# A change to a kernel

A Trainium2 kernel in raw Bass. Each change is traced through the code before it is run; then its result is given, and at the end why.

## The inputs

From the reference program:

~~~python
kernel_name = 'mk_xattn_ffn_d2_seqx_r8_b44a02'
~~~

The reference program's inputs, by name, type and shape:

~~~text
x: float32 [64, 64, 128]
ctx_1024: float32 [64, 64, 128]
mask_1x1xSxS2_ik0: int32 [1, 1, 64, 64]
mask_BxSxS2_ik1: int32 [64, 64, 64]
L0_xattn_w_q: float32 [128, 128]
L0_xattn_w_k: float32 [128, 128]
L0_xattn_w_v: float32 [128, 128]
L0_xattn_w_o: float32 [128, 128]
L0_ffn_w_router: float32 [8, 128]
L0_ffn_w1: float32 [128, 2048]
L0_ffn_w2: float32 [2048, 128]
L1_xattn_wq_kernel: float32 [128, 128]
L1_xattn_wq_bias: float32 [128]
L1_xattn_wk_kernel: float32 [128, 128]
L1_xattn_wk_bias: float32 [128]
L1_xattn_wv_kernel: float32 [128, 128]
L1_xattn_wv_bias: float32 [128]
L1_xattn_wo_kernel: float32 [128, 128]
L1_xattn_wo_bias: float32 [128]
L1_ffn_router_w: float32 [8, 128]
L1_ffn_w1: float32 [8, 128, 512]
L1_ffn_w2: float32 [8, 512, 128]
~~~

## The kernel

This version passes the check below. Parts that the changes do not touch are left out, as marked.

~~~python
import numpy as np
import concourse.bass as bass
from concourse import mybir
from contextlib import ExitStack
F32, F16, BF16 = mybir.dt.float32, mybir.dt.float16, mybir.dt.bfloat16
I32, U32 = mybir.dt.int32, mybir.dt.uint32
ALU, ACT, AX = mybir.AluOpType, mybir.ActivationFunctionType, mybir.AxisListType
B, S, D, H = 64, 64, 128, 16
HD = D // H
P = 128
T = B * S
NT = T // P
SB = 4
ST_TOK = SB * S
STEPS = B // SB
PAIRS = SB // 2
# ... lines 17 to 22 stand in the diff
SLOT_TILES = 72
FU = 8
ROW = D + 2
YROWS = 2 * T
LN_UP = 512.0
W_UP = 2.0 ** 13
DOWN = 2.0 ** -21
# ... lines 30 to 32 left out
        self.sem, self.per = sem, per
    def after(self, n, k=None):
        return n * self.per + (self.per if k is None else k)
def build(nc, a, out):
    ctx = ExitStack()
    with ctx:
        def sb(name, shape, dt=F32):
            return ctx.enter_context(nc.sbuf_tensor(name, shape, dt))
        def ps(name):
            return ctx.enter_context(nc.psum_tensor(name, [P, 512], F32))
        def sem(name):
            return ctx.enter_context(nc.semaphore(name))
        def signal(name, per=1):
            return Signal(sem(name), per)
# ... lines 47 to 49 left out
        rows = sb("rows", [P, NT, ROW])
# ... lines 51 to 54 left out
        ident = cst[:, 0:P]
        headmask = cst[:, P:P + 4]
# ... lines 57 to 61 left out
        upper_b = cstb[:, P:2 * P]
        ones_b = cstb[:, 2 * P:3 * P]
# ... lines 64 to 71 stand in the diff
        w1 = [[sb(f"w1{l}{s}", [P, E * FF[l]], F16) for s in range(2)] for l in range(2)]
        w2 = [[sb(f"w2{l}{s}", [P, E * FT[l] * D], F16) for s in range(2)] for l in range(2)]
        rt_f = sb("rt_f", [P, 2, E])
        NCOL = 19
        amax = sb("amax", [P, NCOL])
        pw = sb("pw", [P, NCOL])
# ... lines 78 to 85 stand in the diff
        biasn0 = sb("biasn0", [P, S], BF16)
        biast0 = sb("biast0", [S, S], BF16)
# ... lines 88 to 93 left out
        half = sb("half", [P, 2])
        xn = sb("xn", [P, 2, D])
# ... lines 96 to 102 stand in the diff
        v_hi = [sb(f"v_hi{p}", [P, SB, HP, 2, HD + 1], F16) for p in range(2)]
        v_lo = [sb(f"v_lo{p}", [P, SB, HP, 2, HD + 1], F16) for p in range(2)]
        nmax = sb("nmax", [P, PAIRS, H])
        nm1 = sb("nm1", [P, PAIRS, H])
        nm3 = sb("nm3", [P, PAIRS, 3, H], BF16)
        nmt = sb("nmt", [3 * H, ST_TOK], BF16)
        p_f = sb("p_f", [P, HP, ST_TOK])
# ... lines 110 to 112 left out
        bias_row, brow_t = p_rows[:, 0:4], p_rows[:, 4:8]
        brow_parts = [p_rows[:, 8:12], p_rows[:, 12:16], p_rows[:, 8:12]]
        p_hi = sb("p_hi", [P, HP, ST_TOK], F16)
        p_lo = sb("p_lo", [P, HP, ST_TOK], F16)
        rden = sb("rden", [P, PAIRS, H])
        o = sb("o", [P, PAIRS, D])
        o_hi = sb("o_hi", [P, ST_TOK], F16)
        o_lo = sb("o_lo", [P, ST_TOK], F16)
        r_hi = sb("r_hi", [P, ST_TOK], F16)
        r_lo = sb("r_lo", [P, ST_TOK], F16)
        top8 = sb("top8", [P, 2, E])
        top8i = sb("top8i", [P, 2, E], U32)
# ... lines 125 to 144 left out
        h_lo = [p_lo[:, 2 * p:2 * p + 2, :].rearrange("p h t -> p (h t)") for p in range(2)]
        ys = [p_f[:, 4 + p // 2, (p % 2) * D:(p % 2 + 1) * D] for p in range(FU)]
        dst = sb("dst", [P, FU], U32)
# ... lines 148 to 154 stand in the diff
        N_FFW = 5
        ld_ffw = [sem(f"ld_ffw{i}") for i in range(N_FFW)]
# ... lines 157 to 162 left out
        ln1 = signal("ln1", 7)
        rs1 = signal("rs1")
# ... lines 165 to 175 stand in the diff
        vl = signal("vl", 2)
        s_mm = signal("s_mm", 4)
        mx = signal("mx", 4)
        nms = signal("nms", 4)
        nt_mm = signal("nt_mm")
        nt_ev = signal("nt_ev")
        st_mm = signal("st_mm", 4)
# ... lines 183 to 189 stand in the diff
        oo_mm = signal("oo_mm")
        xr = signal("xr")
        ln2 = signal("ln2", 7)
        rs2 = signal("rs2")
        kept = signal("kept")
        kept2 = signal("kept2", 2)
        rt_mm = signal("rt_mm")
        rt_hi = signal("rt_hi")
        rt_lo = signal("rt_lo")
        lg_mm = signal("lg_mm")
        top = signal("top", 4)
# ... lines 201 to 219 left out
        CTX, WQ, WK, WV, WO, WR, W1, W2 = 0, (1, 8), (2, 9), (3, 10), (4, 11), (5, 12), (6, 13), (7, 14)
        BQ, BK, BV, BO = 15, 16, 17, 18
        ESC, KAPV, OSC, RSC, GSC, HS, YSC, BKS, BQS, BOS = range(10)
# ... lines 223 to 232 left out
        def wait_step(eng, sig, l, j, k=None):
            if isinstance(j, int):
                j = min(j, STEPS - 1)
                if l * STEPS + j < 0:
                    return
            eng.wait_ge(sig.sem, sig.after(l * STEPS + j, k))
        def apart(eng):
            eng.sem_inc(passed, 1)
# ... lines 241 to 248 left out
        def in_range(j):
            return not isinstance(j, int) or 0 <= j < STEPS
# ... lines 251 to 253 left out
        def prologue_sync(sp):
# ... lines 255 to 261 left out
            sp.dma_start(stage[:, 2048:4096].rearrange("p (k d) -> p k d", d=D), w_dram[0, "w2"]).then_inc(ld_ffw[1], 16)
            sp.wait_ge(pre_dve, mark["stage_used0"])
            sp.dma_start(stage[:, :].rearrange("p (e h) -> p e h", e=E), w_dram[1, "w1"]).then_inc(ld_ffw[2], 16)
            sp.wait_ge(pre_dve, mark["stage_used1"])
            sp.dma_start(stage[:, :].rearrange("p (k d) -> p k d", d=D), w_dram[1, "w2"]).then_inc(ld_ffw[3], 16)
# ... lines 267 to 272 left out
        def prologue_act_loads(act):
            act.dma_start(cst[:, :], a["const_f32"]).then_inc(ld["cst"], 16)
            act.dma_start(cst_f, a["const_tables"]).then_inc(ld["cst"], 16)
            for i, k in enumerate(("bq", "bk", "bv", "bo")):
                act.dma_start(bias_col[:, i:i + 1], a[k].rearrange("(p a) -> p a", a=1)).then_inc(ld["bias"], 16)
                for r in range(3):
                    act.dma_start(bias_row[r:r + 1, i, :], a[k].rearrange("(a n) -> a n", a=1)).then_inc(ld["bias"], 16)
# ... lines 280 to 284 left out
        def scales(c, cols):
# ... lines 286 to 295 left out
            c(nc.vector.tensor_scalar(scl[:, lo:hi], scl[:, lo:hi], W_UP, None, ALU.mult))
            c.wait()
        ATTN_W = [(w, l, n + 4 * l, c) for l in range(2) for n, (w, c) in enumerate(((wq, WQ), (wk, WK), (wv, WV), (wo, WO)))]
# ... lines 299 to 313 stand in the diff
            c(nc.vector.memset(half[:, :], -0.5))
            c(nc.vector.memset(bv_col[:, :], 0.0))
# ... lines 316 to 327 left out
            dve.wait_ge(ld["bias"], 16 * 16)
# ... lines 329 to 331 left out
            dve.wait_ge(ld["ctx"], 16)
# ... lines 333 to 343 left out
            for n, (w, l, m, col) in enumerate(ATTN_W):
                dve.wait_ge(pre_act, NT // 4 + n + 1)
                hi, src = dst_src(w, l, 0, m)
                lo, _ = dst_src(w, l, 1, m)
                c(nc.vector.scalar_tensor_tensor(out=lo, in0=src, scalar=scl[:, col[l]:col[l] + 1], in1=hi,
                                                 op0=ALU.mult, op1=ALU.subtract))
            for l in range(2):
                dve.wait_ge(pre_act, NT // 4 + 8 + l + 1)
# ... lines 352 to 362 stand in the diff
                def product(k, xs_, f, l=l):
                    c(nc.vector.tensor_tensor(col(k), xs_[0], xs_[1], ALU.mult))
# ... lines 365 to 375 left out
                c(nc.vector.tensor_scalar(col(RSC), pc["r"], 1.0 / (LN_UP * W_UP), None, ALU.mult))
                product(BKS, [sc_["c"], sc_["k"]], 1.0)
                c(nc.vector.tensor_scalar(col(BQS), sc_["q"], LN_UP, None, ALU.mult))
# ... lines 379 to 416 stand in the diff
            c.wait()
            mark["attn_ready"] = c.n
# ... lines 419 to 476 left out
        def prologue_pe(pe):
            pe.wait_ge(ld["ctx"], 16)
            pe.wait_ge(ld["cst"], 32)
            for u in range(NT // 4):
# ... lines 481 to 484 left out
                last.then_inc(pre_pe, 1)
            pe.wait_ge(pre_dve, mark["biasn0"])
            nc.tensor.transpose(W[0][0:S, 0:S // 2].bitcast(BF16), biasn0[0:S, :], ident_b[0:S, 0:S]).then_inc(pre_pe, 1)
            pe.wait_ge(pre_dve, mark["biasn1"])
            for u in range(NT // 8):
                if u >= 2:
                    pe.wait_ge(pre_act, NT // 4 + 10 + 4 + 1 + u - 1)
                for t in range(8):
                    last = nc.tensor.transpose(W[1 + u % 2][0:S, t * S:(t + 1) * S].bitcast(BF16), biasn1[:, 8 * u + t, :], ident_b)
                last.then_inc(pre_pe, 1)
# ... lines 495 to 498 left out
        def attn_pe(pe, l):
            def scores(j, p):
                for u in range(4):
                    pair, hf_ = u // 2, u % 2
                    bank = SC[u % 2]
# ... lines 504 to 513 stand in the diff
                    for gl in range(2):
                        g = 2 * hf_ + gl
                        for b2 in range(2):
                            b = 2 * pair + b2
                            last = nc.tensor.matmul(
                                bank[b2 * S:(b2 + 1) * S, gl * 256:(gl + 1) * 256].rearrange("p (h k) -> p h k", k=S),
                                kq[p][:, g, ST_TOK + b * S:ST_TOK + (b + 1) * S],
                                kbd[p][:, g, b], start=False, stop=True, skip_group_check=True)
                    last.then_inc(s_mm.sem, 1)
            def transposed_scores(j, p, u):
                bank = SCT[u % 2]
                if u >= 2:
                    wait_step(pe, ex, l, j, 2 * (u - 1))
                else:
                    wait_step(pe, ex, l, j - 1, 2 * (u + 3))
                if u == 0:
                    wait_step(pe, nt_ev, l, j)
                if l == 0:
                    msk = biast0[:, :].unsqueeze(1).to_broadcast([S, 2 * SB, S])
                    o_ = bank[:, :].rearrange("p (r q) -> p r q", q=S)
                else:
                    msk = biast1[:, bass.ds(j * ST_TOK, ST_TOK)].unsqueeze(1).to_broadcast([S, 2, ST_TOK])
                    o_ = bank[:, :].rearrange("p (r q) -> p r q", r=2)
                apart(pe)
                nc.tensor.matmul(o_, dup_b, msk, start=True, stop=True)
                for v in range(2):
                    hp = 2 * u + v
                    g, hh = hp // 2, hp % 2
                    for b in range(SB):
                        nc.tensor.matmul(bank[:, v * ST_TOK + b * S:v * ST_TOK + (b + 1) * S],
                                         kbd[p][:, g, b, 2 * hh:2 * hh + 2].rearrange("p h k -> p (h k)"),
                                         kq[p][:, g, ST_TOK + b * S:ST_TOK + (b + 1) * S], start=False, stop=True,
                                         skip_group_check=True)
                    last = nc.tensor.matmul(bank[:, v * ST_TOK:(v + 1) * ST_TOK], sel_b[:, hp, :], nmt[:, :],
# ... lines 548 to 566 stand in the diff
                    last = nc.tensor.transpose(bank[:, t * P:(t + 1) * P], src(t), ident)
                last.then_inc(sig.sem, 1)
            def proj(out_, pairs_):
                for k, (lhs, rhs) in enumerate(pairs_):
# ... lines 571 to 708 stand in the diff
                apart(dve)
                for t in range(2):
                    nc.vector.bn_stats(stat[:, which, t, :], src(t)).then_inc(sig.sem, 1)
                for t in range(2):
                    dve.wait_ge(sig.sem, sig.after(l * STEPS + j, t + 1))
                    apart(dve)
                    nc.vector.bn_aggr(mv[:, which, t, :], stat[:, which, t, :]).then_inc(sig.sem, 1)
                dve.wait_ge(sig.sem, sig.after(l * STEPS + j, 4))
                nc.vector.tensor_scalar(ve[:, which, :], mv[:, which, :, 1], 1e-5, None, ALU.add).then_inc(sig.sem, 1)
            def norm(sig, rsig, which, src, dst_, l_, j):
                wait_step(dve, rsig, l, j)
                for t in range(2):
                    nc.vector.tensor_scalar(dst_(t), src(t), mv[:, which, t, 0:1], rs[:, which, t:t + 1],
                                            ALU.subtract, ALU.mult).then_inc(sig.sem, 1)
            def ln1_stats(j):
                stats(ln1, 0, lambda t: x[:, j * PAIRS + t, :], l, j)
            def ln1_norm(j):
                wait_step(dve, xt_mm, l, j - 1)
# ... lines 727 to 736 stand in the diff
                                                SC[u % 2][:, :].rearrange("p (h k) -> p h k", k=S), AX.X, ALU.max,
                                                negate=True).then_inc(mx.sem, 1)
                    wait_step(dve, mx, l, j)
                    wait_step(dve, nt_mm, l, j - 1)
                    nc.vector.tensor_copy(nm3[:, :, 0, :], nmax[:, :, :]).then_inc(nms.sem, 1)
                    wait_step(dve, nms, l, j, 1)
                    nc.vector.tensor_tensor(nm1[:, :, :], nmax[:, :, :], nm3[:, :, 0, :], ALU.subtract).then_inc(nms.sem, 1)
                    wait_step(dve, nms, l, j, 2)
# ... lines 745 to 814 stand in the diff
        def attn_pool(pool, l):
            def power(which, lsig, rsig, j):
                wait_step(pool, lsig, l, j, 5)
                nc.gpsimd.tensor_tensor(rs[:, which, :], ve[:, which, :], half[:, :], ALU.pow).then_inc(rsig.sem, 1)
# ... lines 819 to 841 stand in the diff
            def step(ins):
                c(ins)
# ... lines 844 to 913 left out
        LAG_G, LAG_H, LAG_D, LAG_Y = 2, 3, 4, 5
        def tiles(eng, body, before=None):
# ... lines 916 to 1167 left out
~~~

## The check

Each version is built for the chip and then run in the instruction-level simulator with its race detector on. The run must end, and the outputs must be finite and agree with the reference within bounds. A version can fail by a data race, a semaphore race, a deadlock, NaN or inf, wrong values, a read of memory that it has not written, or a refusal by the build. The simulator fills memory that was never written with NaN and refuses most reads of bytes that still belong to an earlier tile. The race detector takes semaphore waits and drains, with what follows from them, as order. Queue order serves between TensorE's matmuls and transposes, except in the row-tile case below; on another engine it does not order a compute instruction's write after an earlier compute instruction's read, whatever the distance. It also counts as data races, when nothing orders them, two engines on one PSUM bank and 32-partition quadrant, reads included; two matmuls from different row tiles of one tiling mode into one bank and quadrant; and two Pool instructions in which different Q7 cores both read or both write the same 16 partitions, the cores being counted from each operand's start partition. A wait on an engine's compute instruction covers its earlier compute instructions. Most reads of SBUF or PSUM bytes last written under another tensor's name are refused, padding included.

## Change 1, to the kernel above

~~~diff
--- before.py
+++ after.py
@@ -17,6 +17,7 @@
 G = 4
 HPG = H // G
 HP = H // 2
+STACK = 4
 E = 8
 FF = (256, 512)
 FT = tuple(f // P for f in FF)
@@ -64,8 +65,8 @@
         dup_b = cstb[0:S, 3 * P:4 * P]
         sel_b = cstb[0:3 * H, 5 * P:].rearrange("r (h m) -> r h m", h=HP)
         stage = sb("stage", [P, 4096])
-        wq = [[sb(f"wq{l}{s}", [P, G, 4, 32], F16) for s in range(2)] for l in range(2)]
-        wk = [[sb(f"wk{l}{s}", [P, G, 4, 32], F16) for s in range(2)] for l in range(2)]
+        wq = [[sb(f"wq{l}{s}", [P, D], F16) for s in range(2)] for l in range(2)]
+        wk = [[sb(f"wk{l}{s}", [P, D], F16) for s in range(2)] for l in range(2)]
         wv = [[sb(f"wv{l}{s}", [P, D], F16) for s in range(2)] for l in range(2)]
         wo = [[sb(f"wo{l}{s}", [P, D], F16) for s in range(2)] for l in range(2)]
         wr = [[sb(f"wr{l}{s}", [P, E], F16) for s in range(2)] for l in range(2)]
@@ -78,8 +79,7 @@
         scl = sb("scl", [P, NCOL])
         der = sb("der", [P, 2, 12])
         bias_col = sb("bias_col", [P, 4])
-        bstk = sb("bstk", [3, 2, G, 4, 32], BF16)
-        bo_b = sb("bo_b", [3, D], BF16)
+        bias3 = sb("bias3", [3, 3, D], BF16)
         bv_col = sb("bv_col", [P, 2])
         mask0 = sb("mask0", [P, S], I32)
         mask1 = stage[:, 0:NT * S].bitcast(I32)
@@ -96,7 +96,9 @@
         xn2 = sb("xn2", [P, 2, D])
         x_hi = sb("x_hi", [P, ST_TOK], F16)
         x_lo = sb("x_lo", [P, ST_TOK], F16)
+        nat = sb("nat", [P, 2, 2 * ST_TOK], F16)
         kq = [sb(f"kq{p}", [P, G, 2 * ST_TOK], F16) for p in range(2)]
+        pick = sb("pick", [P, 4, G, STACK, 32], F16)
         kbd = [sb(f"kbd{p}", [P, G, SB, HPG, S], F16) for p in range(2)]
         cd_hi = sb("cd_hi", [P, SB, 2, S], F16)
         cd_lo = sb("cd_lo", [P, SB, 2, S], F16)
@@ -148,7 +150,8 @@
         YT = 4
         yb = [stage[:, p * 2 * YT * D:(p + 1) * 2 * YT * D].rearrange("p (t k d) -> p t k d", k=2, d=D) for p in range(2)]
         fill = stage[:, 2048:2048 + ROW]
-        W = [ps(f"W{i}") for i in range(4)]
+        W01 = ctx.enter_context(nc.psum_tensor("W01", [P, 1024], F32))
+        W = [W01[:, 0:512], W01[:, 512:1024], ps("W2"), ps("W3")]
         SC = [ps(f"SC{i}") for i in range(2)]
         SCT = [ps(f"SCT{i}") for i in range(2)]
         ld = {k: sem("ld_" + k) for k in ("ctx", "x", "cst", "attn", "bias", "m0", "m1")}
@@ -165,11 +168,13 @@
         xt_mm = signal("xt_mm")
         xt_hi = signal("xt_hi")
         xt_lo = signal("xt_lo")
-        kq_mm = signal("kq_mm", G)
-        kq_hi = signal("kq_hi", G)
-        kq_lo = signal("kq_lo", 2 * G)
+        kq_mm = signal("kq_mm")
+        kq_hi = signal("kq_hi")
+        kq_lo = signal("kq_lo")
+        sk_mm = signal("sk_mm", G)
+        sk_ev = signal("sk_ev", G)
         kb_v = signal("kb_v", 3 * G)
-        kb_a = signal("kb_a", G)
+        kb_p = signal("kb_p", G)
         cdup = signal("cdup", 2)
         v_mm = signal("v_mm")
         vh = signal("vh", 2)
@@ -183,7 +188,7 @@
         ex = signal("ex", 8)
         pl = signal("pl", 4)
         pv_mm = signal("pv_mm")
-        pvn = signal("pvn", 2)
+        pvn = signal("pvn", 4)
         ot_mm = signal("ot_mm")
         ot_hi = signal("ot_hi")
         ot_lo = signal("ot_lo")
@@ -299,15 +304,10 @@
         FFW = [(w1, 0, W1, 0, 2048), (w2, 0, W2, 2048, 4096), (w1, 1, W1, 0, 4096), (w2, 1, W2, 0, 4096)]
         def dst_src(w, l, s, n):
             src = attn_f[:, n, :]
-            if w in (wq, wk):
-                return w[l][s][:, :, 0, :], src.rearrange("p (g c) -> p g c", g=G)
             return w[l][s][:, :], src
         def prologue_dve(dve):
             c = Chain(dve, pre_dve)
-            for l in range(2):
-                for s in range(2):
-                    c(nc.vector.memset(wq[l][s][:, :, :, :], 0.0))
-                    c(nc.vector.memset(wk[l][s][:, :, :, :], 0.0))
+            c(nc.vector.memset(pick[:, :, :, :, :], 0.0))
             for p in range(2):
                 c(nc.vector.memset(v_hi[p][:, :, :, :, :], 0.0))
                 c(nc.vector.memset(v_lo[p][:, :, :, :, :], 0.0))
@@ -352,11 +352,10 @@
                 c(nc.vector.scalar_tensor_tensor(out=wr[l][1][:, :], in0=rt_f[:, l, :], scalar=scl[:, WR[l]:WR[l] + 1],
                                                  in1=wr[l][0][:, :], op0=ALU.mult, op1=ALU.subtract))
             c.wait()
-            for l in range(2):
-                for s in range(2):
-                    for w in (wq, wk):
-                        for r in (1, 2):
-                            c(nc.vector.tensor_copy(w[l][s][:, :, r, :], w[l][s][:, :, 0, :]))
+            eye = ident.rearrange("p (g x) -> p g x", g=G)
+            for b_, blocks in enumerate(((0, 1), (2,), (0, 2), (1,))):
+                for k in blocks:
+                    c(nc.vector.tensor_copy(pick[:, b_, :, k, :], eye))
             for l in range(2):
                 def col(k, l=l):
                     return der[:, l, k:k + 1]
@@ -379,38 +378,26 @@
                 product(BOS, [col(KAPV), sc_["o"]], 1.0)
             c(nc.vector.tensor_tensor(bv_col[:, 1:2], bias_col[:, 2:3], der[:, 1, KAPV:KAPV + 1], ALU.mult))
             dve.wait_ge(ld["cst"], 32)
-            for i, k in ((0, BQS), (1, BKS), (3, BOS)):
-                c(nc.vector.tensor_scalar(brow_parts[0][:, i, :], bias_row[:, i, :], der[0:3, 1, k:k + 1], None, ALU.mult))
+            for n, (i, k) in enumerate(((0, BQS), (1, BKS), (3, BOS))):
+                dstb, t3 = bias3[:, n, :], brow_t[:, i, :]
+                part = brow_parts[0][:, i, :]
+                c(nc.vector.tensor_scalar(part, bias_row[:, i, :], der[0:3, 1, k:k + 1], None, ALU.mult))
                 c.wait()
-                part = brow_parts[0][:, i, :]
                 for r in range(3):
-                    dstb = bo_b[:, :] if i == 3 else bstk[:, i, :, 3, :]
-                    c(nc.vector.tensor_copy(dstb, part if i == 3 else part.rearrange("p (g c) -> p g c", g=G)))
+                    c(nc.vector.tensor_copy(dstb, part))
                     c.wait()
                     if r == 0:
-                        c(nc.vector.tensor_scalar(brow_t[:, i, :], dstb if i == 3 else dstb, ident[0:3, 0:1], None, ALU.mult)
-                          if i == 3 else nc.vector.tensor_scalar(brow_t[:, i, :].rearrange("p (g c) -> p g c", g=G), dstb,
-                                                                 ident[0:3, 0:1], None, ALU.mult))
+                        c(nc.vector.tensor_scalar(t3, dstb, ident[0:3, 0:1], None, ALU.mult))
                     else:
-                        t3 = brow_t[:, i, :] if i == 3 else brow_t[:, i, :].rearrange("p (g c) -> p g c", g=G)
                         c(nc.vector.scalar_tensor_tensor(out=t3, in0=dstb, scalar=ident[0:3, r:r + 1], in1=t3,
                                                          op0=ALU.mult, op1=ALU.add))
                     c.wait()
                     if r < 2:
                         nxt = brow_parts[r + 1][:, i, :]
-                        if i == 3:
-                            c(nc.vector.tensor_tensor(nxt, part, dstb, ALU.subtract))
-                        else:
-                            c(nc.vector.tensor_tensor(nxt.rearrange("p (g c) -> p g c", g=G), part.rearrange("p (g c) -> p g c", g=G),
-                                                      dstb, ALU.subtract))
+                        c(nc.vector.tensor_tensor(nxt, part, dstb, ALU.subtract))
                         c.wait()
                         part = nxt
-                if i == 3:
-                    c(nc.vector.tensor_copy(bo_b[:, :], brow_t[:, i, :]))
-                else:
-                    c(nc.vector.memset(bstk[:, i, :, 3, :], 0.0))
-                    for r in range(3):
-                        c(nc.vector.tensor_copy(bstk[:, i, :, r, :], brow_t[:, i, :].rearrange("p (g c) -> p g c", g=G)))
+                c(nc.vector.tensor_copy(dstb, t3))
             dve.wait_ge(ld["m0"], 32)
             c(nc.vector.tensor_scalar(biasn0[:, :], mask0[:, :], 0.0, MASKED, ALU.is_equal, ALU.mult))
             mark["biasn0"] = c.n
@@ -504,10 +491,10 @@
                     if u >= 2:
                         wait_step(pe, mx, l, j, u - 1)
                     else:
-                        wait_step(pe, mx, l, j - 1, u + 3)
+                        wait_step(pe, sk_ev, l, j, u + 3)
                     if u == 0:
                         wait_step(pe, kb_v, l, j)
-                        wait_step(pe, kb_a, l, j)
+                        wait_step(pe, kb_p, l, j)
                     msk = biasn0[:, :] if l == 0 else biasn1[:, j * PAIRS + pair, :]
                     nc.tensor.matmul(bank[:, :].rearrange("p (h k) -> p h k", k=S), ident_b,
                                      msk.unsqueeze(1).to_broadcast([P, 8, S]), start=True, stop=True)
@@ -548,19 +535,19 @@
                                             start=False, stop=True, skip_group_check=True)
                 last.then_inc(st_mm.sem, 1)
             def weigh(j, p):
-                wait_step(pe, kq_lo, l, j + 1, 2 * G)
                 wait_step(pe, pl, l, j)
-                wait_step(pe, vh, l, j)
                 wait_step(pe, vl, l, j)
+                wait_step(pe, vl, l, j + 1)
+                wait_step(pe, top, l, j - 2)
                 for pair in range(PAIRS):
-                    for b2 in range(2):
-                        b = 2 * pair + b2
-                        for hp in range(HP):
-                            o_ = W[0][b2 * S:(b2 + 1) * S, pair * 144 + hp * 18:pair * 144 + (hp + 1) * 18]
-                            q_ = slice(b * S, (b + 1) * S)
-                            nc.tensor.matmul(o_, p_hi[:, hp, q_], v_hi[p][:, b, hp].rearrange("p a c -> p (a c)"), start=True, stop=False)
-                            nc.tensor.matmul(o_, p_hi[:, hp, q_], v_lo[p][:, b, hp].rearrange("p a c -> p (a c)"), start=False, stop=False)
-                            last = nc.tensor.matmul(o_, p_lo[:, hp, q_], v_hi[p][:, b, hp].rearrange("p a c -> p (a c)"), start=False, stop=True)
+                    for hp in range(HP):
+                        o_ = W[pair][:, 0:288].rearrange("p (b w) -> p b w", b=2)[:, :, hp * 18:(hp + 1) * 18]
+                        q_ = slice(pair * P, (pair + 1) * P)
+                        ph, plo = p_hi[:, hp, q_], p_lo[:, hp, q_]
+                        vh_, vl_ = (v_[p][:, 2 * pair:2 * pair + 2, hp].rearrange("p b a c -> p b (a c)") for v_ in (v_hi, v_lo))
+                        nc.tensor.matmul(o_, ph, vh_, start=True, stop=False)
+                        nc.tensor.matmul(o_, ph, vl_, start=False, stop=False)
+                        last = nc.tensor.matmul(o_, plo, vh_, start=False, stop=True)
                 last.then_inc(pv_mm.sem, 1)
             def transposes(bank, src, sig, n=2):
                 for t in range(n):
@@ -571,138 +558,155 @@
                     last = nc.tensor.matmul(out_, lhs, rhs, start=(k == 0), stop=(k == len(pairs_) - 1))
                 return last
             ones3 = ones_b[0:3, :].unsqueeze(1).to_broadcast([3, 2, P])
-            def kq_unit(j, p, g, bank):
+            def keys_queries(j):
                 c_hi, c_lo = ctx_hi[:, bass.ds(j * ST_TOK, ST_TOK)], ctx_lo[:, bass.ds(j * ST_TOK, ST_TOK)]
                 for w, o0, r_hi_, r_lo_, bi in ((wk, 0, c_hi, c_lo, 1), (wq, ST_TOK, x_hi[:, :], x_lo[:, :], 0)):
-                    w_hi, w_lo = (w[l][s][:, g].rearrange("p r c -> p (r c)") for s in range(2))
-                    ops = [(w_hi, r_hi_), (w_hi, r_lo_), (w_lo, r_hi_)]
-                    last = proj(bank[:, o0:o0 + ST_TOK], ops)
+                    w_hi, w_lo = w[l][0][:, :], w[l][1][:, :]
+                    last = proj(W[2][:, o0:o0 + ST_TOK], [(w_hi, r_hi_), (w_hi, r_lo_), (w_lo, r_hi_)])
                     if l == 1:
-                        last = nc.tensor.matmul(bank[:, o0:o0 + ST_TOK].rearrange("p (a b) -> p a b", a=2),
-                                                bstk[:, bi, g].rearrange("p r c -> p (r c)"), ones3,
-                                                start=False, stop=True, skip_group_check=True)
+                        last = nc.tensor.matmul(W[2][:, o0:o0 + ST_TOK].rearrange("p (a b) -> p a b", a=2),
+                                                bias3[:, bi, :], ones3, start=False, stop=True, skip_group_check=True)
                 last.then_inc(kq_mm.sem, 1)
+            def stack(j, g):
+                if g == 0:
+                    wait_step(pe, kq_lo, l, j)
+                if g >= 2:
+                    wait_step(pe, sk_ev, l, j, g - 1)
+                else:
+                    wait_step(pe, mx, l, j - 1, g + 3)
+                for w in range(2):
+                    o_ = SC[g % 2][:, w * ST_TOK:(w + 1) * ST_TOK]
+                    last = proj(o_, [(pick[:, 2 * w + s_, g].rearrange("p k x -> p (k x)"), nat[:, s_, w * ST_TOK:(w + 1) * ST_TOK])
+                                     for s_ in range(2)])
+                last.then_inc(sk_mm.sem, 1)
             def body(i, p):
                 q = 1 - p
-                if in_range(i - 1):
-                    scores(i - 1, q)
+                if in_range(i):
+                    wait_step(pe, ln1, l, i)
+                    wait_step(pe, kq_lo, l, i - 1)
+                    transposes(W[2], lambda t: xn[:, t, :], xt_mm)
                 if in_range(i - 2):
                     weigh(i - 2, p)
-                if in_range(i):
-                    wait_step(pe, ln1, l, i)
-                    wait_step(pe, vl, l, i - 1)
-                    transposes(W[1], lambda t: xn[:, t, :], xt_mm)
-                if in_range(i - 3):
-                    j = i - 3
-                    wait_step(pe, ln2, l, j)
-                    wait_step(pe, top, l, j - 1)
-                    transposes(W[2], lambda t: xn2[:, t, :], rt_mm)
                 if in_range(i - 1):
-                    j = i - 1
-                    wait_step(pe, nms, l, j)
-                    wait_step(pe, xr, l, j - 2)
+                    wait_step(pe, nms, l, i - 1)
+                    wait_step(pe, xr, l, i - 3)
                     apart(pe)
                     for t in range(2):
                         last = nc.tensor.transpose(W[3][0:3 * H, t * S:(t + 1) * S].bitcast(BF16),
                                                    nm3[:, t].rearrange("p s h -> p (s h)"), ident_b)
                     last.then_inc(nt_mm.sem, 1)
+                if in_range(i):
+                    wait_step(pe, xt_lo, l, i)
+                    keys_queries(i)
+                if in_range(i - 1):
+                    transposed_scores(i - 1, q, 0)
+                if in_range(i):
+                    stack(i, 0)
+                    stack(i, 1)
                 if in_range(i - 2):
-                    j = i - 2
-                    wait_step(pe, pvn, l, j)
+                    wait_step(pe, pvn, l, i - 2)
                     transposes(W[0], lambda t: o[:, t, :], ot_mm)
-                for g in range(G):
-                    if in_range(i):
-                        if g == 0:
-                            wait_step(pe, xt_lo, l, i)
-                            wait_step(pe, st_mm, l, i - 2)
-                        if g == 1:
-                            wait_step(pe, rt_lo, l, i - 3)
-                        if g == 2:
-                            wait_step(pe, nt_ev, l, i - 1)
-                        if g == 3:
-                            wait_step(pe, ot_lo, l, i - 2)
-                        kq_unit(i, p, g, W[(1 + g) % 4])
-                    if in_range(i - 1):
-                        transposed_scores(i - 1, q, g)
-                if in_range(i):
-                    wait_step(pe, kq_lo, l, i, 2)
+                if in_range(i - 3):
+                    wait_step(pe, ln2, l, i - 3)
+                    wait_step(pe, pvn, l, i - 2)
+                    transposes(W[1], lambda t: xn2[:, t, :], rt_mm)
+                if in_range(i - 1):
+                    transposed_scores(i - 1, q, 1)
+                if in_range(i):
+                    stack(i, 2)
+                    stack(i, 3)
+                if in_range(i - 1):
+                    transposed_scores(i - 1, q, 2)
+                if in_range(i):
+                    wait_step(pe, ot_lo, l, i - 2)
                     wait_step(pe, cdup, l, i)
                     for b in range(SB):
                         c_hi, c_lo = (c_[:, b].rearrange("p r k -> p (r k)") for c_ in (cd_hi, cd_lo))
-                        last = proj(W[1][:, b * D:(b + 1) * D], [(c_hi, wv[l][0][:, :]), (c_hi, wv[l][1][:, :]), (c_lo, wv[l][0][:, :])])
+                        last = proj(W[0][:, b * D:(b + 1) * D], [(c_hi, wv[l][0][:, :]), (c_hi, wv[l][1][:, :]), (c_lo, wv[l][0][:, :])])
                     last.then_inc(v_mm.sem, 1)
-                if in_range(i - 3):
-                    j = i - 3
-                    wait_step(pe, rt_lo, l, j)
-                    wait_step(pe, kq_lo, l, j + 3, 4)
-                    for t in range(2):
-                        h_, l_ = r_hi[:, t * P:(t + 1) * P], r_lo[:, t * P:(t + 1) * P]
-                        last = proj(W[2][:, t * E:(t + 1) * E], [(h_, wr[l][0][:, :]), (h_, wr[l][1][:, :]), (l_, wr[l][0][:, :])])
-                    last.then_inc(lg_mm.sem, 1)
                 if in_range(i - 2):
-                    j = i - 2
-                    wait_step(pe, ot_lo, l, j)
-                    wait_step(pe, kq_lo, l, j + 2, 6)
+                    wait_step(pe, ot_lo, l, i - 2)
+                    wait_step(pe, nt_ev, l, i - 1)
                     for t in range(2):
                         h_, l_ = o_hi[:, t * P:(t + 1) * P], o_lo[:, t * P:(t + 1) * P]
                         last = proj(W[3][:, t * D:(t + 1) * D], [(h_, wo[l][0][:, :]), (h_, wo[l][1][:, :]), (l_, wo[l][0][:, :])])
                         if l == 1:
-                            last = nc.tensor.matmul(W[3][:, t * D:(t + 1) * D], ones_b[0:3, :], bo_b[:, :], start=False, stop=True,
+                            last = nc.tensor.matmul(W[3][:, t * D:(t + 1) * D], ones_b[0:3, :], bias3[:, 2, :], start=False, stop=True,
                                                     skip_group_check=True)
                     last.then_inc(oo_mm.sem, 1)
+                if in_range(i - 1):
+                    transposed_scores(i - 1, q, 3)
+                if in_range(i - 3):
+                    wait_step(pe, rt_lo, l, i - 3)
+                    for t in range(2):
+                        h_, l_ = r_hi[:, t * P:(t + 1) * P], r_lo[:, t * P:(t + 1) * P]
+                        last = proj(W[1][:, t * E:(t + 1) * E], [(h_, wr[l][0][:, :]), (h_, wr[l][1][:, :]), (l_, wr[l][0][:, :])])
+                    last.then_inc(lg_mm.sem, 1)
+                if in_range(i):
+                    scores(i, p)
             steps(pe, body)
         def attn_act(act, l):
+            def exponentials(j, g):
+                wait_step(act, st_mm, l, j, g + 1)
+                if g == 0:
+                    wait_step(act, pv_mm, l, j - 1)
+                wait_step(act, pl, l, j - 1, g + 1)
+                src = SCT[g % 2][:, :].rearrange("p (h q) -> p h q", h=2)
+                nc.scalar.activation(p_f[:, 2 * g:2 * g + 2, :], src, ACT.Exp, scale=der[:, l, ESC:ESC + 1]).then_inc(ex.sem, 1)
+                nc.scalar.activation(p_hi[:, 2 * g:2 * g + 2, :], src, ACT.Exp, scale=der[:, l, ESC:ESC + 1]).then_inc(ex.sem, 1)
+            def stack(j, p, g):
+                wait_step(act, sk_mm, l, j, g + 1)
+                if g == 0:
+                    wait_step(act, st_mm, l, j - 2)
+                nc.scalar.activation(kq[p][:, g, :], SC[g % 2][:, :], ACT.Copy).then_inc(sk_ev.sem, 1)
             def body(i, p):
-                q = 1 - p
                 if in_range(i):
                     wait_step(act, xt_mm, l, i)
                     wait_step(act, kq_mm, l, i - 1)
-                    nc.scalar.activation(x_hi[:, :], W[1][:, 0:ST_TOK], ACT.Copy, scale=LN_UP).then_inc(xt_hi.sem, 1)
+                    nc.scalar.activation(x_hi[:, :], W[2][:, 0:ST_TOK], ACT.Copy, scale=LN_UP).then_inc(xt_hi.sem, 1)
+                if in_range(i - 1):
+                    wait_step(act, nt_mm, l, i - 1)
+                    wait_step(act, st_mm, l, i - 2)
+                    nc.scalar.activation(nmt[:, :], W[3][0:3 * H, 0:P].bitcast(BF16), ACT.Copy).then_inc(nt_ev.sem, 1)
+                if in_range(i):
+                    wait_step(act, kq_mm, l, i)
+                    wait_step(act, sk_mm, l, i - 1)
+                    nc.scalar.activation(nat[:, 0, :], W[2][:, :], ACT.Copy, scale=DOWN).then_inc(kq_hi.sem, 1)
+                if in_range(i - 1):
+                    exponentials(i - 1, 0)
+                if in_range(i):
+                    stack(i, p, 0)
+                    stack(i, p, 1)
+                if in_range(i - 2):
+                    wait_step(act, ot_mm, l, i - 2)
+                    wait_step(act, oo_mm, l, i - 3)
+                    nc.scalar.activation(o_hi[:, :], W[0][:, 0:ST_TOK], ACT.Identity, bias=bv_col[:, l:l + 1]).then_inc(ot_hi.sem, 1)
+                if in_range(i - 3):
+                    wait_step(act, rt_mm, l, i - 3)
+                    wait_step(act, lg_mm, l, i - 4)
+                    nc.scalar.activation(r_hi[:, :], W[1][:, 0:ST_TOK], ACT.Copy, scale=LN_UP).then_inc(rt_hi.sem, 1)
+                if in_range(i):
                     wait_step(act, v_mm, l, i - 1)
                     for cd, c_ in ((cd_hi, ctx_hi), (cd_lo, ctx_lo)):
                         src = c_[:, bass.ds(i * ST_TOK, ST_TOK)].rearrange("p (b k) -> p b k", k=S)
                         nc.scalar.activation(cd[:, :, :, :], src.unsqueeze(2).to_broadcast([P, SB, 2, S]), ACT.Copy).then_inc(cdup.sem, 1)
-                if in_range(i - 3):
-                    j = i - 3
-                    wait_step(act, rt_mm, l, j)
-                    wait_step(act, lg_mm, l, j - 1)
-                    nc.scalar.activation(r_hi[:, :], W[2][:, 0:ST_TOK], ACT.Copy, scale=LN_UP).then_inc(rt_hi.sem, 1)
                 if in_range(i - 1):
-                    j = i - 1
-                    wait_step(act, nt_mm, l, j)
-                    wait_step(act, st_mm, l, j - 1)
-                    nc.scalar.activation(nmt[:, :], W[3][0:3 * H, 0:P].bitcast(BF16), ACT.Copy).then_inc(nt_ev.sem, 1)
-                if in_range(i - 2):
-                    j = i - 2
-                    wait_step(act, ot_mm, l, j)
-                    wait_step(act, oo_mm, l, j - 1)
-                    nc.scalar.activation(o_hi[:, :], W[0][:, 0:ST_TOK], ACT.Identity, bias=bv_col[:, l:l + 1]).then_inc(ot_hi.sem, 1)
-                for g in range(G):
-                    if in_range(i):
-                        wait_step(act, kq_mm, l, i, g + 1)
-                        if g == 0:
-                            wait_step(act, st_mm, l, i - 2)
-                        nc.scalar.activation(kq[p][:, g, :], W[(1 + g) % 4][:, :], ACT.Copy, scale=DOWN).then_inc(kq_hi.sem, 1)
-                    if in_range(i - 1):
-                        j = i - 1
-                        wait_step(act, st_mm, l, j, g + 1)
-                        if g == 0:
-                            wait_step(act, pv_mm, l, j - 1)
-                        wait_step(act, pl, l, j - 1, g + 1)
-                        src = SCT[g % 2][:, :].rearrange("p (h q) -> p h q", h=2)
-                        nc.scalar.activation(p_f[:, 2 * g:2 * g + 2, :], src, ACT.Exp, scale=der[:, l, ESC:ESC + 1]).then_inc(ex.sem, 1)
-                        nc.scalar.activation(p_hi[:, 2 * g:2 * g + 2, :], src, ACT.Exp, scale=der[:, l, ESC:ESC + 1]).then_inc(ex.sem, 1)
-                    if in_range(i):
-                        wait_step(act, kq_lo, l, i, 2 * g + 1)
-                        nc.scalar.activation(kbd[p][:, g, :, 3, :], kq[p][:, g, 0:ST_TOK].rearrange("p (b k) -> p b k", k=S), ACT.Copy, scale=headmask[:, 3:4]).then_inc(kb_a.sem, 1)
+                    exponentials(i - 1, 1)
+                if in_range(i):
+                    stack(i, p, 2)
+                    stack(i, p, 3)
+                if in_range(i - 1):
+                    exponentials(i - 1, 2)
                 if in_range(i):
                     wait_step(act, v_mm, l, i)
                     wait_step(act, pv_mm, l, i - 2)
                     for h2 in range(2):
                         hs = slice(h2 * S, (h2 + 1) * S)
-                        src = W[1][hs, :].rearrange("p (b h a c) -> p (b h) a c", b=SB, a=2, c=HD)[:, :, h2, :]
+                        src = W[0][hs, :].rearrange("p (b h a c) -> p (b h) a c", b=SB, a=2, c=HD)[:, :, h2, :]
                         nc.scalar.activation(v_hi[p][hs].rearrange("p b h a c -> p (b h) a c")[:, :, h2, 0:HD], src, ACT.Copy,
                                              scale=DOWN).then_inc(vh.sem, 1)
+                if in_range(i - 1):
+                    exponentials(i - 1, 3)
             steps(act, body)
         def attn_dve(dve, l):
             def stats(sig, which, src, l_, j):
@@ -727,10 +731,80 @@
                 norm(ln1, rs1, 0, lambda t: x[:, j * PAIRS + t, :], lambda t: xn[:, t, :], l, j)
             def lo_of(out_, in0, s_, in1, sig, op0=ALU.mult):
                 nc.vector.scalar_tensor_tensor(out=out_, in0=in0, scalar=s_, in1=in1, op0=op0, op1=ALU.subtract).then_inc(sig.sem, 1)
+            def heads_apart(j, p, g):
+                wait_step(dve, sk_ev, l, j, g + 1)
+                for h in range(3):
+                    nc.vector.tensor_scalar(kbd[p][:, g, :, h, :], kq[p][:, g, 0:ST_TOK].rearrange("p (b k) -> p b k", k=S), headmask[:, h:h + 1], None,
+                                            ALU.mult).then_inc(kb_v.sem, 1)
             def body(i, p):
-                q = 1 - p
-                if in_range(i - 1):
-                    j = i - 1
+                if in_range(i):
+                    wait_step(dve, xt_hi, l, i)
+                    lo_of(x_lo[:, :], W[2][:, 0:ST_TOK], LN_UP, x_hi[:, :], xt_lo)
+                if in_range(i - 2):
+                    j = i - 2
+                    wait_step(dve, pv_mm, l, j)
+                    num = [W01[b2 * S:(b2 + 1) * S, :].rearrange("p (r w) -> p r w", r=PAIRS)[:, :, b2 * 144:(b2 + 1) * 144]
+                           .rearrange("p r (h c) -> p r h c", c=HD + 1) for b2 in range(2)]
+                    rows_of = [slice(b2 * S, (b2 + 1) * S) for b2 in range(2)]
+                    for b2 in range(2):
+                        nc.vector.reciprocal(rden[rows_of[b2], :, :], num[b2][:, :, :, HD]).then_inc(pvn.sem, 1)
+                    wait_step(dve, ot_mm, l, j - 1)
+                    for b2 in range(2):
+                        wait_step(dve, pvn, l, j, b2 + 1)
+                        nc.vector.tensor_tensor(o[rows_of[b2], :, :].rearrange("p r (h c) -> p r h c", c=HD), num[b2][:, :, :, 0:HD],
+                                                rden[rows_of[b2], :, :].unsqueeze(3).to_broadcast([S, PAIRS, H, HD]), ALU.mult).then_inc(pvn.sem, 1)
+                if in_range(i):
+                    wait_step(dve, kq_hi, l, i)
+                    lo_of(nat[:, 1, :], W[2][:, :], DOWN, nat[:, 0, :], kq_lo)
+                if in_range(i + 1):
+                    ln1_stats(i + 1)
+                if in_range(i - 2):
+                    wait_step(dve, ot_hi, l, i - 2)
+                    lo_of(o_lo[:, :], W[0][:, 0:ST_TOK], bv_col[:, l:l + 1], o_hi[:, :], ot_lo, ALU.add)
+                if in_range(i - 3):
+                    wait_step(dve, rt_hi, l, i - 3)
+                    lo_of(r_lo[:, :], W[1][:, 0:ST_TOK], LN_UP, r_hi[:, :], rt_lo)
+                if in_range(i):
+                    heads_apart(i, p, 0)
+                    heads_apart(i, p, 1)
+                if in_range(i + 1):
+                    ln1_norm(i + 1)
+                if in_range(i):
+                    heads_apart(i, p, 2)
+                    heads_apart(i, p, 3)
+                if in_range(i - 2):
+                    j = i - 2
+                    wait_step(dve, oo_mm, l, j)
+                    xj = x[:, bass.ds(j * PAIRS, 2), :].rearrange("p t d -> p (t d)")
+                    nc.vector.scalar_tensor_tensor(out=xj, in0=W[3][:, 0:ST_TOK], scalar=der[:, l, OSC:OSC + 1], in1=xj,
+                                                   op0=ALU.mult, op1=ALU.add).then_inc(xr.sem, 1)
+                    wait_step(dve, xr, l, j)
+                    stats(ln2, 1, lambda t: x[:, j * PAIRS + t, :], l, j)
+                if in_range(i):
+                    wait_step(dve, vh, l, i)
+                    for h2 in range(2):
+                        hs = slice(h2 * S, (h2 + 1) * S)
+                        src = W[0][hs, :].rearrange("p (b h a c) -> p (b h) a c", b=SB, a=2, c=HD)[:, :, h2, :]
+                        hi, lo = (v_[p][hs].rearrange("p b h a c -> p (b h) a c")[:, :, h2, 0:HD] for v_ in (v_hi, v_lo))
+                        lo_of(lo, src, DOWN, hi, vl)
+                if in_range(i - 2):
+                    j = i - 2
+                    wait_step(dve, rt_mm, l, j - 1)
+                    wait_step(dve, kept, l, j - 1)
+                    norm(ln2, rs2, 1, lambda t: x[:, j * PAIRS + t, :], lambda t: xn2[:, t, :], l, j)
+                if in_range(i - 3):
+                    j = i - 3
+                    wait_step(dve, lg_mm, l, j)
+                    wait_step(dve, kept2, l, j - 1)
+                    for t in range(2):
+                        apart(dve)
+                        nc.vector.max(top8[:, t, :], W[1][:, t * E:(t + 1) * E]).then_inc(top.sem, 1)
+                    for t in range(2):
+                        wait_step(dve, top, l, j, t + 1)
+                        apart(dve)
+                        nc.vector.max_index(top8i[:, t, :], top8[:, t, :], W[1][:, t * E:(t + 1) * E]).then_inc(top.sem, 1)
+                if in_range(i):
+                    j = i
                     for u in range(4):
                         wait_step(dve, s_mm, l, j, u + 1)
                         nc.vector.tensor_reduce(nmax[:, u // 2, 8 * (u % 2):8 * (u % 2) + 8],
@@ -745,70 +819,6 @@
                     nc.vector.tensor_copy(nm3[:, :, 1, :], nm1[:, :, :]).then_inc(nms.sem, 1)
                     wait_step(dve, nms, l, j, 3)
                     nc.vector.tensor_tensor(nm3[:, :, 2, :], nm1[:, :, :], nm3[:, :, 1, :], ALU.subtract).then_inc(nms.sem, 1)
-                if in_range(i - 2):
-                    j = i - 2
-                    num = W[0][:, 0:288].rearrange("p (r h c) -> p r h c", r=PAIRS, c=HD + 1)
-                    wait_step(dve, pv_mm, l, j)
-                    nc.vector.reciprocal(rden[:, :, :], num[:, :, :, HD]).then_inc(pvn.sem, 1)
-                    wait_step(dve, pvn, l, j, 1)
-                    wait_step(dve, ot_mm, l, j - 1)
-                    nc.vector.tensor_tensor(o[:, :, :].rearrange("p r (h c) -> p r h c", c=HD), num[:, :, :, 0:HD],
-                                            rden[:, :, :].unsqueeze(3).to_broadcast([P, PAIRS, H, HD]), ALU.mult).then_inc(pvn.sem, 1)
-                if in_range(i):
-                    wait_step(dve, xt_hi, l, i)
-                    lo_of(x_lo[:, :], W[1][:, 0:ST_TOK], LN_UP, x_hi[:, :], xt_lo)
-                if in_range(i - 3):
-                    wait_step(dve, rt_hi, l, i - 3)
-                    lo_of(r_lo[:, :], W[2][:, 0:ST_TOK], LN_UP, r_hi[:, :], rt_lo)
-                if in_range(i + 1):
-                    ln1_stats(i + 1)
-                if in_range(i - 2):
-                    wait_step(dve, ot_hi, l, i - 2)
-                    lo_of(o_lo[:, :], W[0][:, 0:ST_TOK], bv_col[:, l:l + 1], o_hi[:, :], ot_lo, ALU.add)
-                for g in range(G):
-                    if in_range(i):
-                        wait_step(dve, kq_hi, l, i, g + 1)
-                        bank = W[(1 + g) % 4]
-                        k_ = kq[p][64:96, g, 0:ST_TOK]
-                        q_ = kq[p][32:64, g, ST_TOK:]
-                        lo_of(k_, bank[64:96, 0:ST_TOK], DOWN, k_, kq_lo)
-                        lo_of(q_, bank[32:64, ST_TOK:], DOWN, q_, kq_lo)
-                        wait_step(dve, kq_lo, l, i, 2 * g + 1)
-                        for h in range(3):
-                            nc.vector.tensor_scalar(kbd[p][:, g, :, h, :], kq[p][:, g, 0:ST_TOK].rearrange("p (b k) -> p b k", k=S), headmask[:, h:h + 1], None,
-                                                    ALU.mult).then_inc(kb_v.sem, 1)
-                if in_range(i):
-                    wait_step(dve, vh, l, i)
-                    for h2 in range(2):
-                        hs = slice(h2 * S, (h2 + 1) * S)
-                        src = W[1][hs, :].rearrange("p (b h a c) -> p (b h) a c", b=SB, a=2, c=HD)[:, :, h2, :]
-                        hi, lo = (v_[p][hs].rearrange("p b h a c -> p (b h) a c")[:, :, h2, 0:HD] for v_ in (v_hi, v_lo))
-                        lo_of(lo, src, DOWN, hi, vl)
-                if in_range(i - 3):
-                    j = i - 3
-                    wait_step(dve, lg_mm, l, j)
-                    wait_step(dve, kept2, l, j - 1)
-                    for t in range(2):
-                        apart(dve)
-                        nc.vector.max(top8[:, t, :], W[2][:, t * E:(t + 1) * E]).then_inc(top.sem, 1)
-                        wait_step(dve, top, l, j, 2 * t + 1)
-                        apart(dve)
-                        nc.vector.max_index(top8i[:, t, :], top8[:, t, :], W[2][:, t * E:(t + 1) * E]).then_inc(top.sem, 1)
-                if in_range(i - 2):
-                    j = i - 2
-                    wait_step(dve, oo_mm, l, j)
-                    xj = x[:, bass.ds(j * PAIRS, 2), :].rearrange("p t d -> p (t d)")
-                    nc.vector.scalar_tensor_tensor(out=xj, in0=W[3][:, 0:ST_TOK], scalar=der[:, l, OSC:OSC + 1], in1=xj,
-                                                   op0=ALU.mult, op1=ALU.add).then_inc(xr.sem, 1)
-                    wait_step(dve, xr, l, j)
-                    stats(ln2, 1, lambda t: x[:, j * PAIRS + t, :], l, j)
-                if in_range(i + 1):
-                    ln1_norm(i + 1)
-                if in_range(i - 2):
-                    j = i - 2
-                    wait_step(dve, rt_mm, l, j - 1)
-                    wait_step(dve, kept, l, j - 1)
-                    norm(ln2, rs2, 1, lambda t: x[:, j * PAIRS + t, :], lambda t: xn2[:, t, :], l, j)
             ln1_stats(0)
             ln1_norm(0)
             steps(dve, body)
@@ -819,23 +829,30 @@
             def body(i, p):
                 if in_range(i + 1):
                     power(0, ln1, rs1, i + 1)
-                if in_range(i - 1):
-                    j = i - 1
-                    wait_step(pool, pv_mm, l, j - 1)
-                    for u in range(4):
+                for u in range(4):
+                    if in_range(i - 1):
+                        j = i - 1
+                        if u == 0:
+                            wait_step(pool, pv_mm, l, j - 1)
                         wait_step(pool, ex, l, j, 2 * u + 2)
                         nc.gpsimd.tensor_tensor(p_lo[:, 2 * u:2 * u + 2, :], p_f[:, 2 * u:2 * u + 2, :],
                                                 p_hi[:, 2 * u:2 * u + 2, :], ALU.subtract).then_inc(pl.sem, 1)
+                    if u in (0, 1) and in_range(i):
+                        for g in (2 * u, 2 * u + 1):
+                            wait_step(pool, sk_ev, l, i, g + 1)
+                            apart(pool)
+                            nc.gpsimd.tensor_scalar(kbd[p][:, g, :, 3, :], kq[p][:, g, 0:ST_TOK].rearrange("p (b k) -> p b k", k=S), headmask[:, 3:4], None,
+                                                    ALU.mult).then_inc(kb_p.sem, 1)
+                    if u == 2 and in_range(i - 2):
+                        power(1, ln2, rs2, i - 2)
+                if in_range(i - 2):
+                    wait_step(pool, ln2, l, i - 2)
+                    nc.gpsimd.tensor_copy(rows[:, bass.ds((i - 2) * PAIRS, 2), 0:D], xn2[:, :, :]).then_inc(kept.sem, 1)
                 if in_range(i - 3):
                     j = i - 3
                     wait_step(pool, top, l, j)
                     nc.gpsimd.tensor_copy(lg8[:, bass.ds(j * PAIRS, 2), :], top8[:, :, :]).then_inc(kept2.sem, 1)
                     nc.gpsimd.tensor_copy(ix8[:, bass.ds(j * PAIRS, 2), :], top8i[:, :, :]).then_inc(kept2.sem, 1)
-                if in_range(i - 2):
-                    j = i - 2
-                    power(1, ln2, rs2, j)
-                    wait_step(pool, ln2, l, j)
-                    nc.gpsimd.tensor_copy(rows[:, bass.ds(j * PAIRS, 2), 0:D], xn2[:, :, :]).then_inc(kept.sem, 1)
             power(0, ln1, rs1, 0)
             steps(pool, body)
         def route_dve(dve, l, c):
~~~

### Trace

1. The hunks in order.
 - `STACK = 4`. `wq`, `wk` shrink to [P,128]; `bstk`, `bo_b` become `bias3`; `nat` and `pick` are new.
 - `W01` spans two banks; `W[0]`, `W[1]` are its halves.
 - Signals: `kq_*` go to one per step, `sk_mm`, `sk_ev`, `kb_p` are new, `kb_a` goes, `pvn` is 4.
 - Prologue: `pick` memset and copies; bias split rewritten.
 - PE: `scores` waits, `weigh`, `keys_queries`, `stack`, new body order.
 - ACT, DVE and Pool bodies reordered; `kbd` head 3 moves to Pool.

2. Space. Eight weights lose 768 B each (6144). `bstk` 2048 and `bo_b` 256 go, `bias3` 768 comes. `nat` adds 2048 and `pick` 4096. The net is 1536 B less. PSUM is 2+2+2+2 = 8 banks.

3. `pick`. The memset precedes the `c.wait()` that stands before the copies. `eye` reads `ident`, yet the printed `dve.wait_ge(ld["cst"], 32)` comes later. Is that read ordered after the load? PE has `pe.wait_ge(ld["cst"], 32)` before its NT//4 transpose groups, which raise `pre_pe`. DVE has already passed `dve.wait_ge(pre_act, NT // 4 + 8 + l + 1)`. The ACT link is in left-out lines, but PE's `pe.wait_ge(pre_act, NT // 4 + 10 + 4 + 1 + u - 1)` shows the same count starting with NT//4 increments, matching evacuation of those groups. The chain cst, PE, ACT, DVE very likely orders it; the unseen link is a small residue.

4. Meaning of `pick`. `eye[p,g,x]` is 1 at p = 32g+x, so output row 32k+x takes nat row 32g+x. K gets hi in blocks 0 and 1, lo in 2; Q gets hi in 0 and 2, lo in 1. The products are hi·hi + hi·lo + lo·hi, the same three as before. Block 3 is zero. `proj` accumulates the two picks with start on the first; the second half's start clears bits only after the first half has finished.

5. `bias3`. Row r must hold the r-th bf16 term. `t3` starts as `dstb*ident[0:3,0]` and adds `dstb*ident[0:3,r]`, so row r receives term r; the final copy puts it in `dstb`. Each dependent pair has `c.wait()` between. Indices 0, 1, 2 are q, k, o, matching `bi` and `bias3[:, 2, :]`. The bias matmul adds with start=False before the other half's start.

6. `weigh`. lhsT is 128 tokens (two batches) and rhs [P,2,18], so each row block also gets the other batch's product. `num[b2]` picks rows b2·64 and columns b2·144 to +144 in each 512-wide bank: 16 heads × 9 = 144 = 8×18. The diagonal is right, and unused columns are written but not read. `o` and `rden` use the same partitions. Only one tensor input of the `tensor_tensor` is in PSUM, as the Trainium skill's PSUM page requires.

7. `W[0]` in body i: weigh(i-2), DVE `pvn`, o transposes after `pvn(i-2)`, `o_hi`, `o_lo`, V after `ot_lo(i-2)`, `vh`, `vl`. The next weigh waits `vl(j+1)`. At i=1, l=0 there is no real `ot_lo`; can V(1) overwrite V(0) while DVE reads it? PE has waited `kq_lo(1)`, a DVE instruction later than `vl(0)`, and `cdup(1)`, later than `vh(0)` on ACT. Covered. At i=17, `vl(16)` clamps to 15.

8. `W[1]`: weigh waits `top(i-4)`; the transposes wait `pvn(i-2)`, which is all four increments; logits wait `rt_lo(i-3)`; `top(i-3)` follows. At l=1, i=2 the wait names layer-0 step 14, not 15, but `vl(1)` of layer 1 is a later DVE instruction than all of layer 0. At i=18 the `pvn` wait clamps to 15.

9. `W[2]`: transposes wait `kq_lo(i-1)`; `kq_mm` waits `xt_lo(i)`, itself after `xt_hi`. `W[3]`: nt waits `xr(i-3)`, the previous user; `oo_mm` waits `nt_ev(i-1)`.

10. SC banks. stack(0) waits mx(i-1,3), i.e. u=2 on bank 0; stack(1) waits 4. Stacks 2 and 3 wait `sk_ev` 1 and 2. Score u=0 waits `sk_ev` 3 (g=2, bank 0), u=1 waits 4, u=2 and 3 wait mx 1 and 2. ACT, DVE and PE never meet on a bank.

11. `nat`: ACT waits `sk_mm(i-1)`, the last reader; DVE's lo half follows `kq_hi`; `stack` waits `kq_lo`. `kq[p]`: ACT waits `st_mm(i-2)`, and PE had by then waited `kb_v(i-2)` and `kb_p(i-2)`, so DVE and Pool reads are covered too. `kbd[p]` writers wait `sk_ev(i)`, which follows that same wait. Pool writes only head 3 and DVE heads 0 to 2.

12. Pool operands are SBUF, all 128 partitions from 0, so each core keeps its own 16 partitions. `headmask[:, 3:4]` is a per-partition scalar from `cst`.

13. DVE write-after-read cases, since its queue gives no such order. `rden`: reciprocal(j) follows `pv_mm(j)`, behind PE's `vl(j+1)` wait, later on DVE than the multiply of j-1. `o` waits `ot_mm(j-1)`. `mv[0]`: body i first waits `xt_hi(i)`, behind PE's wait on `ln1(i)`. `mv[1]`: `rt_hi(i-3)` precedes ln2 stats and is behind PE's `ln2(i-3)`. `top8` waits `kept2(j-1)`, which is behind the whole of `top(j-1)`. `nm1`: `nt_mm(j-1)` follows PE's complete `nms(j-1)` wait.

14. `pvn` counts: reciprocals give 1 and 2, multiplies 3 and 4; waits b2+1 name the reciprocals. All increments come from DVE alone. For `top`, both max instructions come first and max_index waits 1 and 2, matching.

15. Deadlock, middle trip i=5. PE: xt(5), needing `ln1(5)` from DVE body 4; weigh(3), needing `pl(3)` and `vl(4)` from bodies 4; nt(4); KQ(5); transposed(4,0). ACT does exp 0, stacks 0 and 1, `o_hi`, `r_hi`. PE's transposed(4,2) needs exp 0 and transposed(4,3) needs exp 1, which ACT places before stacks 2 and 3. Pool's power(1, 3) needs `ln2(3)`, five increments, after `oo_mm(3)`; that needs nothing from Pool later than this point. DVE's ln2 norm then gets `rs2`. Pool's `kbd` 2 and 3 come at u=1, before that power, after exp 1. `scores(5)` then has `kb_p`. No cycle.

16. First trip and tail. At i=0 Pool skips p_lo and still makes all four `kbd` slices. At i=16 to 18 stacks, V and scores drop out together on every engine. A dynamic body from i=3 would give top(-1), whose target is 0.

17. Other WAR pairs: `v_hi[p]` waits `pv_mm(i-2)`, `v_lo` follows `vh`; `p_hi` waits `pv_mm(j-1)`; `p_f` waits `pl(j-1,g+1)`; `xn2` waits `rt_mm` and `kept`. How left-out route and FFN code uses `W` is not visible; list entries still slice as [P,512].

18. Weighing: no fault found. The riskiest new access is the copy from `eye` ahead of DVE's printed cst wait, closed by `dve.wait_ge(pre_act, NT // 4 + 8 + l + 1)` through PE's cst wait. Next is V on `W[0]` at i=1, closed by `kq_lo(1)`. The forecast is a pass.

Verdict before the run: it passes the check (chance of passing: 82 in 100).

### Result

The version failed with a data race.

~~~text
PsumBankConflict: PSUM bank conflict (core 0): PE WRITE(W01) and the earlier DVE READ(W01) both use PSUM bank 1, partitions 0-31, and nothing orders them: the earlier instruction is DVE instruction #927 and engine PE is only synchronized with DVE instructions through #925.
Prior Instruction I-1247 : DVE Max out=[dt.float32@top8_set+8:[[16, 128], [1, 8]]] in=[dt.float32@W01_set+520:[[1024, 128], [1, 8]]]  update:S[top]++1
Current Instruction I-8016 :  PE Matmult wait:S[pvn]>=64 out=[dt.float32@W01_set+512:[[1024, 128], [1, 128]]] in=[dt.float32@cst_set:[[214, 128], [1, 128]], dt.float32@xn2_set:[[256, 128], [1, 128]]] start_tensor_calc=True stop_tensor_calc=True is_transpose=True tile_size=(128, 128) tile_position=(0, 0) 
~~~

## Trying a fix

PE's transpose of `xn2` into `W[1]` (`W01` offset 512) is not ordered after the second DVE `max` (#927), which reads columns 8 to 15 there. Its wait `pvn` >= 64 is 16 steps of 4, step 15 of layer 0. At i=18 the transposes are for step 15. DVE body 17 runs the step 15 norm, then `max` for step 14, so `ln2` of step 15 stops just before the two `max` instructions, #925. The change moved the `top` wait from this block into `weigh`; i=18 has no `weigh`, as i-2 is 16. The transposes need `top(i-4)`, which also covers both `max_index` reads. The wait belongs in their own block; the one in `weigh` must stay, since it writes `W[1]` earlier. In the other printed tails, `W[0]` and `W[3]` are covered by `pvn` and `ot_lo`.

~~~diff
--- before.py
+++ after.py
@@ -610,4 +610,5 @@
                     wait_step(pe, ln2, l, i - 3)
                     wait_step(pe, pvn, l, i - 2)
+                    wait_step(pe, top, l, i - 4)
                     transposes(W[1], lambda t: xn2[:, t, :], rt_mm)
                 if in_range(i - 1):
~~~

At i=18 the wait names step 14, all four `top` increments, so both `max` and both `max_index` reads end first. They need `lg_mm(14)` from PE body 17 and `kept2(13)` from Pool body 16, so no cycle arises. In earlier trips `weigh` already waited for the same count; at i=3 of layer 0 the target is skipped or zero. No space or count changes. The remaining risk is layer 1 and the left-out route and FFN code, which this failure may have hidden. Chance of passing: 85 in 100.

The patched version passed the check.

The pass confirms that the missing `top` order was the fault and that nothing it hid fails the check; the patched version was not run on a chip. The patch cures the fault by ordering the transposes after the reads. On trips where `weigh` runs, its earlier wait has the same target, so the new one adds no order. No overlap that was safe and no part of the change is given up.

## Why change 1 failed

TensorE and VectorE may not meet on one bank and quadrant: that is the checker's rule and the Trainium skill's PSUM page, which reports `PSUM_COLLISION` and wrong reads. Before the change, `wait_step(pe, top, l, j - 1)` stood in the transposes' own block. The transposes could also replace logits before `max_index` reads them. A chip could be harmed, since nothing orders the two engines there either.

The trace in hindsight. Step 8 went wrong. It took "weigh waits `top(i-4)`" as protection for every transpose into `W[1]`, then observed "At i=18 the `pvn` wait clamps to 15" and stopped. It never asked whether `weigh` runs at i=18. Step 16 treated the tail as groups that "drop out together", without asking which waits vanish with them. The guards show it: `weigh` stands under `in_range(i - 2)`, the transposes under `in_range(i - 3)`.

Step 13's reason for `rden` also fails at j=15: `vl(16)` clamps to 15, in DVE body 15, while the multiply of 14 is in body 16. The pair is still ordered, because PE waits `pvn(14)` at i=16 before `weigh(15)`. The byte counts of step 2 recount correctly.

To carry over. When a software-pipeline change moves a bank's protecting wait from the writer's own block into another stage's block, compare the two `in_range` guards and run the last trip, where one stage runs and the other does not. A wait on a different signal, clamped or not, replaces the one that vanished only if the count it names is reached after the reads to be covered. `ot_lo(15)` does so for `W[3]` at i=17; `pvn(15)` does not for `W[1]` at i=18.
